# A change to a kernel

A Trainium2 kernel in raw Bass. Each change is traced through the code before it is run; then its result is given, and at the end why.

## The inputs

From the reference program:

~~~python
kernel_name = 'mk_early_fusion_embed_d1_tok_img1024_r4_f2f66d'
~~~

The reference program's inputs, by name, type and shape:

~~~text
x: float32 [32, 3, 96, 96]
x_txt: int32 [32, 77]
L0_tok_ln1_g: float32 [768]
L0_tok_ln1_b: float32 [768]
L0_tok_W_proj: float32 [768, 256]
L0_tok_b_proj: float32 [256]
L0_tok_ln2_g: float32 [256]
L0_tok_ln2_b: float32 [256]
L0_tok_cls_token: float32 [1, 1, 256]
L0_tok_pos_emb: float32 [1, 37, 256]
L0_txt_coeff_weight: float32 [50257, 4]
L0_txt_base_embed_weight: float32 [4, 256]
L0_txt_lang_bias: float32 [4, 256]
L0_attn_wq: float32 [256, 256]
L0_attn_wk: float32 [256, 256]
L0_attn_wv: float32 [256, 256]
L0_attn_wo: float32 [256, 256]
L0_ffn_gw1: float32 [64, 256]
L0_ffn_gb1: float32 [64]
L0_ffn_gw2: float32 [8, 64]
L0_ffn_gb2: float32 [8]
L0_ffn_qWm: float32 [256, 256]
L0_ffn_qU: float32 [8, 256, 16]
L0_ffn_qS: float32 [8, 16]
L0_ffn_qV: float32 [8, 16, 256]
L0_ffn_qb: float32 [256]
L0_ffn_kWm: float32 [256, 256]
L0_ffn_kU: float32 [8, 256, 16]
L0_ffn_kS: float32 [8, 16]
L0_ffn_kV: float32 [8, 16, 256]
L0_ffn_kb: float32 [256]
L0_ffn_vWm: float32 [256, 256]
L0_ffn_vU: float32 [8, 256, 16]
L0_ffn_vS: float32 [8, 16]
L0_ffn_vV: float32 [8, 16, 256]
L0_ffn_vb: float32 [256]
L0_ffn_oWm: float32 [256, 256]
L0_ffn_oU: float32 [8, 256, 16]
L0_ffn_oS: float32 [8, 16]
L0_ffn_oV: float32 [8, 16, 256]
L0_ffn_ob: float32 [256]
~~~

## The kernel

This version passes the check below. Parts that the changes do not touch are left out, as marked.

~~~python
from contextlib import ExitStack
import concourse.bass as bass
from concourse import mybir
F32 = mybir.dt.float32
BF16 = mybir.dt.bfloat16
I32 = mybir.dt.int32
U32 = mybir.dt.uint32
ALU = mybir.AluOpType
ACT = mybir.ActivationFunctionType
AX = mybir.AxisListType
B = 32
D = 256
KC = D // 128
HEADS, HD = 16, 16
HALF_HEADS = HEADS // 2
PATCH, CH, SIDE = 16, 3, 96
GRID = SIDE // PATCH
NP = GRID * GRID
PD = CH * PATCH * PATCH
PCH = PD // 128
TXT = 77
IMG = NP + 1
T = TXT + IMG
G = 4
GT = G * T
NG = B // G
NB = 4
GATHER_P = 112
GATHER_N = B * TXT // GATHER_P
E, R, GH = 8, 16, 64
ER = E * R
VW = 32
LN_EPS = 1e-5
DEN_EPS = 1e-6
Q_SCALE = HD ** -0.5
PROJ = ("q", "k", "v", "o")
PARTS = 3
ROWS = 6 * HD
class Event:
    def __init__(self, sem, per_group=1, unit=1, first=0, bias=0):
        self.sem, self.per_group, self.unit, self.first, self.bias = sem, per_group, unit, first, bias
    def of(self, it, shift):
        return self
    def wait(self, eng, it, shift, n, alone=None):
        j, base = it
        done = self.per_group * (base + shift - self.first) + n + 1
        v = self.unit * done + self.bias
        if j is None:
            if done > 0:
                eng.wait_ge(self.sem, v)
            return
        assert v > 0
        eng.wait_ge(self.sem, j * (2 * self.unit * self.per_group) + v)
        if alone is not None:
            eng.sem_inc(alone, 1)
class LayerEvent:
    def __init__(self, linear, mixture, per_group):
        self.events = (Event(linear, per_group), Event(mixture, per_group, first=NG))
    def of(self, it, shift):
        return self.events[is_mixture(it, shift)]
    def wait(self, eng, it, shift, n, alone=None):
        self.of(it, shift).wait(eng, it, shift, n, alone)
class ParityEvent:
    def __init__(self, sems, per_group):
        self.sems, self.per_group = sems, per_group
    def sem(self, it, shift):
        return self.sems[(it[1] + shift) % 2]
    def wait(self, eng, it, shift):
        j, base = it
        v = 16 * self.per_group * ((base + shift) // 2 + 1)
        if j is not None or v > 0:
            eng.wait_ge(self.sem(it, shift), v if j is None else j * (16 * self.per_group) + v)
def is_mixture(it, shift):
    return it[1] + shift >= NG
def sample(it, shift, s):
    j, base = it
    b = G * (base + shift - NG * is_mixture(it, shift)) + s
    return b if j is None else j * (2 * G) + b
def span(it, shift, n=G):
    b = sample(it, shift, 0)
    return slice(b, b + n) if isinstance(b, int) else bass.ds(b, n)
def slot(tensor, r):
    return r if tensor == 0 else PARTS - 1 - r
def run_iterations(eng, body):
    body((None, -2))
    body((None, -1))
    for first in (0, NG):
        with eng.Fori(0, (NG - 2) // 2) as j:
            body((j, first))
            body((j, first + 1))
        body((None, first + NG - 2))
        body((None, first + NG - 1))
def steps_of(it):
    found = []
    for name, *args in LINEAR_STEPS if it[1] < NG - 2 else MIXTURE_STEPS:
        if name == "S":
            shift = 1 if args[0] == G else 0
        elif name.endswith("+"):
            name, shift = name[:-1], 1
            if not is_mixture(it, shift):
                continue
        else:
            shift = GROUP_OF[name]
        group = it[1] + shift
        if it[0] is None and group >= 2 * NG or name in MIXTURE_ONLY and not is_mixture(it, shift):
            continue
        found.append((name, args, shift, it[0] is not None or group >= 0))
    return found
def embed(nc, ctx, A, k):
    with ExitStack() as c:
        def sb(name, shape, dt=F32):
            return c.enter_context(nc.sbuf_tensor(name, shape, dt))
        def sem(name):
            return c.enter_context(nc.semaphore(name))
        HB = B // 2
        PR = HB * GRID
# ... lines 117 to 157 left out
        psX = [c.enter_context(nc.psum_tensor(f"psX{n}", [128, 512], F32)) for n in range(4)]
        psY = [c.enter_context(nc.psum_tensor(f"psY{n}", [128, 512], F32)) for n in range(2)]
        psW = [c.enter_context(nc.psum_tensor(f"psW{n}", [128, 512], F32)) for n in range(2)]
        tok = nc.dram_tensor("tok_scratch", (B, IMG, D), F32).ap()
# ... lines 162 to 194 left out
        NCT = -(-GATHER_N // G)
        with nc.Block() as block:
            @block.sync
            def _(sp):
                for h in range(2):
                    for ch in range(CH):
                        sp.dma_start(ximg[h][:, ch].rearrange("p y x -> p (y x)"),
                                     A["x"][h * HB:(h + 1) * HB, ch].rearrange("b (h y) x -> b h (y x)", h=GRID)
                                     ).then_inc(x_loaded[h], 16)
                for ch in range(CH):
                    sp.dma_start(wraw[:, 2 * ch:2 * ch + 2],
                                 A["tok_W_proj"].rearrange("(h p c) e -> c p h e", c=CH, h=2)[ch]
                                 ).then_inc(tokw_loaded, 16)
                for t, name in ((g1, "tok_ln1_g"), (b1, "tok_ln1_b")):
                    sp.dma_start(t[:].rearrange("p (c h) -> p c h", c=CH),
                                 A[name].rearrange("(h p c) -> p c h", c=CH, h=2),
                                 allow_slow_non_contiguous=True).then_inc(tokw_loaded, 16)
                for t, name in ((bproj, "tok_b_proj"), (g2, "tok_ln2_g"), (b2, "tok_ln2_b")):
                    sp.dma_start(t[:], A[name].partition_broadcast(PR)).then_inc(tokc_loaded, 16)
                patch_pos = A["tok_pos_emb"][0, 1:IMG].rearrange("(h w) e -> h w e", h=GRID)
                sp.dma_start(pos[:], patch_pos.unsqueeze(0).broadcast_to([HB, GRID, GRID, D])
                             ).then_inc(tokc_loaded, 16)
                sp.dma_start(cls[:, 0], A["tok_cls_token"][0, 0].partition_broadcast(B)).then_inc(cls_loaded, 16)
                sp.dma_start(cls[:, 1], A["tok_pos_emb"][0, 0].partition_broadcast(B)).then_inc(cls_loaded, 16)
                sp.wait_ge(cls_ready, 1)
                sp.dma_start(tok[:, 0], cls_out[:]).then_inc(tok_stored, 16)
                for h in range(2):
                    sp.wait_ge(z_ready, h + 1)
                    sp.dma_start(tok[h * HB:(h + 1) * HB, 1:].rearrange("b (h w) e -> b h (w e)", h=GRID),
                                 y[:].rearrange("p w e -> p (w e)")).then_inc(tok_stored, 16)
                    sp.wait_ge(tok_stored, 16 * (h + 2))
                    sp.dma_start(k["hid"][TXT:T, h * HB:(h + 1) * HB],
                                 tok[h * HB:(h + 1) * HB].rearrange("b n e -> n b e")).then_inc(tok_loaded, 16)
                sp.wait_ge(tok_loaded, 32)
            @block.scalar
# ... lines 230 to 299 left out
            def _(pool):
                pool.dma_start(idx[:], A["x_txt"].rearrange("b t -> (b t)").rearrange("(p n) -> p n", p=GATHER_P)
                               ).then_inc(idx_loaded, 16)
                nc.gpsimd.memset(nhalf[:], -0.5).then_inc(const_ready, 1)
                nc.gpsimd.memset(lang[:], 0.0).then_inc(const_ready, 1)
                nc.gpsimd.memset(bscale[:], 0.1).then_inc(const_ready, 1)
                nc.gpsimd.memset(k["ident"][:], 0.0).then_inc(const_ready, 1)
                pool.wait_ge(const_ready, 4)
                nc.gpsimd.affine_select(out=k["ident"][:], in_=k["ident"][:], compare_op=ALU.not_equal, fill=1.0,
                                        base=0, pattern=[[-1, 128]], channel_multiplier=1).then_inc(const_ready, 1)
                nc.gpsimd.affine_select(out=bscale[:], in_=bscale[:], compare_op=ALU.is_ge, fill=float(D) ** 0.5,
                                        base=-NB, pattern=[[0, 1]], channel_multiplier=1).then_inc(const_ready, 1)
                pool.wait_ge(idx_loaded, 16)
                for n in range(GATHER_N):
                    nc.gpsimd.indirect_dma_start(
                        coef[:, n], None, A["txt_coeff_weight"],
                        bass.IndirectOffsetOnAxis(ap=idx[:, n:n + 1], axis=0)).then_inc(gathered, 16)
                nc.gpsimd.memset(k["mask"][:], 1.0).then_inc(const_ready, 1)
                nc.gpsimd.memset(k["lneps_half"][:], -0.5).then_inc(const_ready, 1)
                nc.gpsimd.memset(coefT[:], 1.0).then_inc(const_ready, 1)
                nc.gpsimd.memset(k["h1"][:], 1.0).then_inc(const_ready, 1)
                pool.wait_ge(const_ready, 10)
                nc.gpsimd.affine_select(out=k["mask"][0:TXT, 0:TXT], in_=k["mask"][0:TXT, 0:TXT],
                                        compare_op=ALU.is_ge, fill=0.0, base=0, pattern=[[1, TXT]],
                                        channel_multiplier=-1).then_inc(const_ready, 1)
                nc.gpsimd.affine_select(out=k["mask"][:, TXT:T], in_=k["mask"][:, TXT:T],
                                        compare_op=ALU.is_ge, fill=0.0, base=TXT, pattern=[[1, IMG]],
                                        channel_multiplier=-1).then_inc(const_ready, 1)
                pool.wait_ge(const_ready, 12)
                nc.gpsimd.affine_select(out=k["mask"][:, TXT:T], in_=k["mask"][:, TXT:T],
                                        compare_op=ALU.is_ge, fill=0.0, base=-TXT, pattern=[[0, IMG]],
                                        channel_multiplier=1).then_inc(const_ready, 1)
                nc.gpsimd.iota(k["iota"][:], pattern=[[1, E]], base=0, channel_multiplier=0).then_inc(const_ready, 1)
                pool.wait_ge(const_ready, 14)
                nc.gpsimd.tensor_copy(k["iotaf"][:], k["iota"][:]).then_inc(const_ready, 1)
                for p in range(2):
                    nc.gpsimd.memset(k[f"v_ext{p}"][:], 0.0).then_inc(const_ready, 1)
                pool.wait_ge(const_ready, 17)
                for p in range(2):
                    nc.gpsimd.memset(k[f"v_ext{p}"][:, :, :, HD:HD + 1], 1.0).then_inc(const_ready, 1)
                pool.wait_ge(const_ready, 19)
                for h in range(2):
                    pool.wait_ge(pst, 19 * h + 19)
                    nc.gpsimd.tensor_tensor(prs[:, h], pve[:, h], nhalf[:], ALU.pow).then_inc(prs_ready, 1)
                for h in range(2):
                    pool.wait_ge(yst, 13 * h + 13)
                    nc.gpsimd.tensor_tensor(yrs[:], yve[:], nhalf[:], ALU.pow).then_inc(yrs_ready, 1)
# ... lines 347 to 361 left out
                def patch_norm(h, ws=range(GRID)):
                    dve.wait_ge(prs_ready, h + 1)
                    for w in ws:
                        if h:
                            dve.wait_ge(xt_filled, 2 * (w + 1))
                        xs = ximg[h][:, :, :, w * PATCH:(w + 1) * PATCH]
                        nc.vector.tensor_scalar(patch[:, w].rearrange("p (c y x) -> p c y x", c=CH, y=PATCH), xs, pmv[:, h, w, 0:1], prs[:, h, w:w + 1],
                                                ALU.subtract, ALU.mult).then_inc(xnorm, 1)
# ... lines 370 to 474 left out
                def patch_transposes(n):
                    h, w = divmod(n, GRID)
                    pe.wait_ge(xnorm, n + 1)
                    for a in range(2):
                        if n >= 2:
                            pe.wait_ge(xt_ready, 2 * (n - 2) + a + 1)
                        for i in range(3):
                            mm = nc.tensor.transpose(psX[2 * (n % 2) + a][:, i * PR:(i + 1) * PR],
                                                     patch[:, w, (3 * a + i) * 128:(3 * a + i + 1) * 128],
                                                     ident[0:PR, 0:PR])
                        mm.then_inc(xt_filled, 1)
# ... lines 486 to 501 left out
                    if m >= 2:
                        pe.wait_ge(ct_ready, m - 1)
                    for i in range(min(G, GATHER_N - G * m)):
                        mm = nc.tensor.transpose(psW[m % 2][0:NB, i * GATHER_P:(i + 1) * GATHER_P],
                                                 coef[:, G * m + i], ident[0:GATHER_P, 0:GATHER_P])
                    mm.then_inc(ct_filled, 1)
                pe.wait_ge(ct_ready, NCT)
                pe.wait_ge(base_ready, 2)
                pe.wait_ge(y_ready, 2 * GRID)
                for n in range(B // 2):
                    if n >= 2:
                        pe.wait_ge(txt_ready, n - 1)
                    for i in range(2):
                        b = 2 * n + i
                        mm = nc.tensor.matmul(psY[n % 2][0:TXT, i * D:(i + 1) * D],
                                              coefT[:, b * TXT:(b + 1) * TXT], base5[:], start=True, stop=True)
                    mm.then_inc(txt_filled, 1)
LINEAR_STEPS = (
    ("LN",), ("AV", 0), ("V", 0), ("TN", 0), ("S", 1), ("LNX",), ("TC", 0), ("XT",), ("OUT", 0),
    ("AV", 1), ("QK", 0), ("TN", 1), ("S", 2), ("TC", 1), ("QK", 1), ("OUT", 1), ("P", 0),
    ("AV", 2), ("QK", 2), ("TN", 2), ("S", 3), ("D", 0), ("TC", 2), ("QK", 3), ("OUT", 2), ("P", 1),
    ("AV", 3), ("S", 4), ("TN", 3), ("PACK", 0), ("V", 1), ("D", 1), ("TC", 3), ("OUT", 3), ("PACK", 1),
)
MIXTURE_STEPS = (
    ("LN",), ("HB",), ("AV", 0), ("V", 0), ("TN", 0), ("D+", 1), ("S", 1), ("LNX",), ("TC", 0), ("OV", 0), ("XT",),
    ("PACK+", 1), ("OUT", 0),
    ("AV", 1), ("G", 0), ("TN", 1), ("S", 2), ("G", 1), ("TC", 1), ("V", 1), ("OV", 1), ("M", 0), ("OUT", 1),
    ("AV", 2), ("G", 2), ("XV", 0), ("TN", 2), ("S", 3), ("M", 1), ("TC", 2), ("XV", 1), ("OV", 2), ("M", 2),
    ("OUT", 2),
    ("M", 3), ("AV", 3), ("QK", 0), ("TN", 3), ("MT",), ("QK", 1), ("TC", 3), ("XV", 2), ("P", 0), ("OV", 3),
    ("QK", 2), ("D", 0), ("OUT", 3), ("PACK", 0), ("QK", 3), ("S", 4), ("P", 1), ("STORE",),
)
GROUP_OF = dict(LN=2, LNX=2, XT=2, QK=2, P=2, D=2, PACK=2, G=2, XV=2, V=1, M=1, MT=1, HB=1,
                AV=0, TN=0, TC=0, OV=0, OUT=0, STORE=0)
MIXTURE_ONLY = ("HB", "G", "XV", "M", "MT", "OV", "STORE")
def attention(nc, A, k, out):
    with ExitStack() as c:
        def sb(name, shape, dt=F32):
            return c.enter_context(nc.sbuf_tensor(f"a_{name}", shape, dt))
        def psum(name, shape):
            return c.enter_context(nc.psum_tensor(f"a_{name}", shape, F32))
        def sem(name):
            return c.enter_context(nc.semaphore(f"a_{name}"))
        def event(name, per_group=1, unit=1, first=0, bias=0):
            return Event(sem(name), per_group, unit, first, bias)
        def layer_event(name, per_group):
            return LayerEvent(sem(f"{name}_lin"), sem(f"{name}_mix"), per_group)
        hid, ident = k["hid"], k["ident"]
        v_ext = [k["v_ext0"], k["v_ext1"]]
# ... lines 551 to 564 left out
        ctxt = sb("ctxt", [T, HEADS, HD])
        ctxT = sb("ctxT", [128, KC, T])
        pooled = sb("pooled", [128, KC, G])
        top = sb("top", [G, 8])
# ... lines 569 to 580 left out
        xvs_v = [sb(f"xvs_v{p}", [128, GT]) for p in range(2)]
        xvo = sb("xvo", [128, T])
        mrow = sb("mrow", [T, HEADS, G])
        mneg = sb("mneg", [HEADS * G, T])
        mparts = sb("mparts", [HEADS * G, PARTS, T], BF16)
        psS = psum("psS", [128, 4, 512])
        psA = [psum(f"psA{n}", [128, 512]) for n in range(2)]
        psO = psum("psO", [128, 512])
        psN = psum("psN", [128, 512])
        scratch = [[nc.dram_tensor(f"{n}_scratch{p}", (PARTS, HD, HALF_HEADS, KC, GT), BF16).ap()
                    for p in range(2)] for n in "qk"]
# ... lines 592 to 611 left out
        def mixture_event(name, per_group=1, unit=1):
            return event(name, per_group, unit, NG)
# ... lines 614 to 618 left out
        xv_filled, xvs_ready = mixture_event("xv_filled", 3), mixture_event("xvs_ready", 3)
        ov_filled, xvo_ready = mixture_event("ov_filled", G), mixture_event("xvo_ready", G)
        m_filled, max_done = mixture_event("m_filled", 2 * G), mixture_event("max_done", 2 * G)
        mt_filled, mneg_ready = mixture_event("mt_filled"), mixture_event("mneg_ready")
        mpart, mpacked = mixture_event("mpart", 4), mixture_event("mpacked", 3, 16)
        hob_ready, stores = mixture_event("hob_ready"), mixture_event("stores", 2, 16)
        def pair(p):
            return psS[0:T, 2 * p:2 * p + 2, 0:GT].rearrange("p a (h t) -> p a h t", h=G)
        def buffer(it, sh):
            return (it[1] + sh) % 2
        class Ring:
            def __init__(self):
                self.turn = 1
            def take(self):
                self.turn = 1 - self.turn
                return self.turn
        def body_of(part, ring=None):
            def body(it):
                for name, args, sh, live in steps_of(it):
                    if name in part:
                        part[name](it, sh, live, *args)
                    elif ring is not None and name in USES_RING:
                        for _ in range(USES_RING[name]):
                            ring.take()
            return body
        USES_RING = dict(XT=KC, QK=1, V=1, MT=1, G=1, XV=1)
        with nc.Block() as block:
            @block.tensor
            def _(pe):
                occupant = {}
                ring = Ring()
                def fill(it, bank, event_, shift, n):
                    if bank in occupant:
                        ev, sh, m = occupant[bank]
                        ev.wait(pe, it, sh, m)
                    occupant[bank] = (event_, shift, n)
                def next_a(it, event_, shift, n):
                    a = ring.take()
                    fill(it, ("A", a), event_, shift, n)
                    return psA[a]
                def accumulate(ps, *products):
                    for n, (lhsT, rhs) in enumerate(products):
                        mm = nc.tensor.matmul(ps, lhsT, rhs, start=(n == 0), stop=(n == len(products) - 1))
                    return mm
                def XT(it, sh, live):
                    for kc in range(KC):
                        ps = next_a(it, xnT_ready, sh, kc)
                        if not live:
                            continue
                        if kc == 0:
                            xn_ready.wait(pe, it, sh, G - 1)
                        for s in range(G):
                            mm = nc.tensor.transpose(ps[:, s * T:(s + 1) * T],
                                                     xn[:, s, kc * 128:(kc + 1) * 128], ident[0:T, 0:T])
                        mm.then_inc(xt_filled.sem, 1)
                def QK(it, sh, live, n):
                    mix = is_mixture(it, sh)
                    ps = next_a(it, qx_ready if mix else qk_relu, sh, n)
                    if not live:
                        return
                    tensor, cc = divmod(n, KC)
# ... lines 680 to 685 left out
                    if mix:
                        if cc == 0:
                            xvs_ready.wait(pe, it, sh, tensor)
                        products.append((k["uT_" + name][:, cols], xvs[tensor][:]))
                    accumulate(ps[:, 0:GT], *products).then_inc(qk_filled.sem, 1)
                def V(it, sh, live, n):
                    mix = is_mixture(it, sh)
                    ps = next_a(it, v_ready, sh, n)
                    if not live:
                        return
                    w, x = k["mT_v" if mix else "lw_v"], xnT[buffer(it, sh)]
                    if mix:
                        xvs_ready.wait(pe, it, sh, 2)
                    for i in range(2):
                        cols = slice((2 * n + i) * T, (2 * n + i + 1) * T)
                        products = [(x[:, kc, cols], w[:, kc]) for kc in range(KC)]
                        if mix:
                            products.append((xvs_v[buffer(it, sh)][:, cols], k["uT_v"][:]))
                        mm = accumulate(ps[0:T, i * D:(i + 1) * D], *products)
                    mm.then_inc(v_filled.sem, 1)
                def heads(it, sh, s, rows, stationary, moving, filled, p):
                    par = buffer(it, sh)
                    cols = slice(s * T, (s + 1) * T)
                    for n in range(8 * p, 8 * p + 8):
                        mm = nc.tensor.matmul(psS[0:T, n // G, (n % G) * T:(n % G + 1) * T],
                                              stationary[par][0:rows, n, cols], moving[par][0:rows, n, cols],
                                              start=True, stop=True)
                    mm.then_inc(filled.sem, 1)
                def S(it, sh, live, s):
                    s %= G
                    mix = is_mixture(it, sh)
                    for p in range(2):
                        fill(it, ("S", p), probs_ready, sh, 2 * s + p)
                        if not live:
                            continue
                        if s == 0 and p == 0:
                            if mix:
                                mpacked.wait(pe, it, sh, 2)
                                if it[0] is None:
                                    pe.wait_ge(init_pool, 3)
                            else:
                                packed[0].wait(pe, it, sh)
                                packed[1].wait(pe, it, sh)
                        heads(it, sh, s, ROWS + PARTS if mix else ROWS, pack[1], pack[0], s_filled, p)
                def M(it, sh, live, s):
                    for p in range(2):
                        fill(it, ("S", p), max_done, sh, 2 * s + p)
                        if s == 0 and p == 0:
                            packed[0].wait(pe, it, sh)
                            packed[1].wait(pe, it, sh)
                        heads(it, sh, s, ROWS, pack[0], pack[1], m_filled, p)
                def MT(it, sh, live):
                    ps = next_a(it, mneg_ready, sh, 0)
                    max_done.wait(pe, it, sh, 2 * G - 1, alone=passed["pe"])
                    nc.tensor.transpose(ps[0:HEADS * G, 0:T], mrow[:].rearrange("p h b -> p (h b)"),
                                        ident[0:T, 0:T]).then_inc(mt_filled.sem, 1)
                def G_(it, sh, live, n):
                    if n == 0:
                        ps = next_a(it, h1_ready, sh, 0)
                        pool_ready.wait(pe, it, sh, 0)
                        accumulate(ps[0:GH, 0:G], *((k["gw1T"][:, kc], pooled[:, kc]) for kc in range(KC))
                                   ).then_inc(h1_filled.sem, 1)
                    elif n == 1:
# ... lines 749 to 752 left out
                    else:
                        ps = next_a(it, cT_ready, sh, 3)
                        gate.wait(pe, it, sh, 8, alone=passed["pe"])
                        nc.tensor.transpose(ps[:, 0:G], gwide[:].rearrange("p e r -> p (e r)"), ident[0:G, 0:G]
                                            ).then_inc(gt_filled.sem, 1)
                def XV(it, sh, live, n):
                    ps = next_a(it, xvs_ready, sh, n)
                    w, x = k["vT_" + PROJ[n]], xnT[buffer(it, sh)]
                    accumulate(ps[:, 0:GT], *((w[:, kc], x[:, kc]) for kc in range(KC))).then_inc(xv_filled.sem, 1)
                def AV(it, sh, live, s):
                    fill(it, "O", avT_ready, sh, s)
                    if not live:
                        return
                    if s % 2 == 0:
                        v_ready.wait(pe, it, sh, s // 2)
                    for p in range(2):
                        probs_ready.wait(pe, it, sh, 2 * s + p)
                        for n in range(8 * p, 8 * p + 8):
                            h = (n % KC) * HALF_HEADS + n // KC
                            mm = nc.tensor.matmul(psO[VW * (h % 4):VW * (h % 4 + 1), (h // 4) * T:(h // 4 + 1) * T],
                                                  v_ext[buffer(it, sh)][:, s, h], probs[s % 2][:, n],
                                                  start=True, stop=True, skip_group_check=True)
                    mm.then_inc(av_filled.sem, 1)
                def TN(it, sh, live, s):
                    fill(it, "N", ctx_ready, sh, s)
                    if live:
                        avT_ready.wait(pe, it, sh, s)
                        for n in range(4):
                            mm = nc.tensor.transpose(psN[0:T, n * 128:(n + 1) * 128], avT[:, n], ident[:])
                        mm.then_inc(tn_filled.sem, 1)
                def TC(it, sh, live, s):
                    fill(it, "N", ctxT_ready, sh, 2 * s + 1)
                    if live:
                        for kc in range(KC):
                            mm = nc.tensor.transpose(
                                psN[:, kc * T:(kc + 1) * T],
                                ctxt[:, kc * HALF_HEADS:(kc + 1) * HALF_HEADS].rearrange("p h d -> p (h d)"),
                                ident[0:T, 0:T])
                        mm.then_inc(tc_filled.sem, 1)
                def OV(it, sh, live, s):
                    fill(it, "O", xvo_ready, sh, s)
                    ctxT_ready.wait(pe, it, sh, 2 * s + 1)
                    accumulate(psO[:, 0:T], *((k["vT_o"][:, kc], ctxT[:, kc]) for kc in range(KC))
                               ).then_inc(ov_filled.sem, 1)
                def OUT(it, sh, live, s):
                    mix = is_mixture(it, sh)
                    fill(it, "O", res_ready, sh, s)
                    if not live:
                        return
                    ctxT_ready.wait(pe, it, sh, 2 * s + 1)
                    w = k["mT_o" if mix else "lw_o"]
                    products = [(ctxT[:, kc], w[:, kc]) for kc in range(KC)]
                    if mix:
                        products.append((xvo[:], k["uT_o"][:]))
                    accumulate(psO[0:T, 0:D], *products).then_inc(out_filled.sem, 1)
                run = body_of(dict(XT=XT, QK=QK, V=V, S=S, M=M, MT=MT, G=G_, XV=XV, AV=AV, TN=TN, TC=TC, OV=OV,
                                   OUT=OUT))
                def body(it):
                    for bank, (ev, sh, n) in occupant.items():
                        occupant[bank] = (ev, sh - 1, n)
                    run(it)
                run_iterations(pe, body)
            @block.scalar
            def _(act):
                ring = Ring()
                def XT(it, sh, live):
                    for kc in range(KC):
                        ps = psA[ring.take()]
                        if live:
                            xt_filled.wait(act, it, sh, kc)
                            nc.scalar.activation(xnT[buffer(it, sh)][:, kc], ps[:, 0:GT], ACT.Copy
                                                 ).then_inc(xnT_ready.sem, 1)
                def QK(it, sh, live, n):
                    ps = psA[ring.take()]
                    if not live:
                        return
                    tensor, cc = divmod(n, KC)
                    qk_filled.wait(act, it, sh, n)
                    if cc == 0:
                        p3_ready[tensor].wait(act, it, sh - 1, 0)
                    if is_mixture(it, sh):
                        nc.scalar.activation(qx[tensor][:, cc], ps[:, 0:GT], ACT.Identity,
                                             bias=k["bias_qs" if tensor == 0 else "bias_k"][:, cc:cc + 1],
# ... lines 836 to 844 left out
                def P(it, sh, live, tensor):
                    if live:
                        qx_ready.wait(act, it, sh, KC * tensor + KC - 1)
                        stored[tensor].wait(act, it, sh - 1, 0)
                        nc.scalar.activation(parts[tensor][:, slot(tensor, 0)], qx[tensor][:], ACT.Copy
                                             ).then_inc(p1_ready.sem, 1)
                def D_(it, sh, live, tensor):
                    if live and (tensor == 1 or not is_mixture(it, sh)):
                        r_ready[tensor].wait(act, it, sh, 0)
                        nc.scalar.activation(parts[tensor][:, slot(tensor, 1)], qx[tensor][:], ACT.Copy
                                             ).then_inc(p2_ready[tensor].of(it, sh).sem, 1)
                def V(it, sh, live, n):
                    ps = psA[ring.take()]
                    if live:
                        v_filled.wait(act, it, sh, n)
                        nc.scalar.activation(
                            v_ext[buffer(it, sh)][:, 2 * n:2 * n + 2, :, 0:HD],
                            ps[0:T].rearrange("p (b h d) -> p b h d", b=2, h=HEADS), ACT.Copy
                        ).then_inc(v_ready.sem, 1)
                def S(it, sh, live, s):
                    s %= G
                    if not (live and is_mixture(it, sh)):
                        return
                    for p in range(2):
                        s_filled.wait(act, it, sh, 2 * s + p)
                        nc.scalar.activation(
                            probs[s % 2][:, 8 * p:8 * p + 8].rearrange("p (a h) t -> p a h t", a=2),
                            pair(p), ACT.Exp).then_inc(probs_ready.of(it, sh).sem, 1)
                def MT(it, sh, live):
                    ps = psA[ring.take()]
                    mt_filled.wait(act, it, sh, 0)
                    if it[0] is not None or not it[1] + sh == NG:
                        mpart.wait(act, it, sh - 1, 3)
                    nc.scalar.activation(mneg[:], ps[0:HEADS * G, 0:T], ACT.Copy, scale=-1.0
                                         ).then_inc(mneg_ready.sem, 1)
                def G_(it, sh, live, n):
                    ps = psA[ring.take()]
                    if n == 0:
                        h1_filled.wait(act, it, sh, 0)
                        nc.scalar.activation(k["h1"][0:GH], ps[0:GH, 0:G], ACT.Relu, bias=k["gb1"][:, 0:1],
                                             scale=1.0 / T).then_inc(h1_ready.sem, 1)
                    if n == 1:
                        gate.wait(act, it, sh, 1)
                        nc.scalar.activation(gexp[:], gdiff[:], ACT.Exp).then_inc(gexp_ready.sem, 1)
                def AV(it, sh, live, s):
                    if live:
                        av_filled.wait(act, it, sh, s)
                        nc.scalar.activation(avT[:].rearrange("p g t -> p (g t)"), psO[:, 0:GT], ACT.Copy
                                             ).then_inc(avT_ready.sem, 1)
                def TC(it, sh, live, s):
                    if live:
                        tc_filled.wait(act, it, sh, s)
                        for kc in range(KC):
                            src = psN[:, kc * T:(kc + 1) * T]
                            if is_mixture(it, sh):
                                nc.scalar.activation(ctxT[:, kc], src, ACT.Identity, bias=k["bias_v"][:, kc:kc + 1]
                                                     ).then_inc(ctxT_ready.sem, 1)
                            else:
                                nc.scalar.activation(ctxT[:, kc], src, ACT.Copy).then_inc(ctxT_ready.sem, 1)
                act.sem_inc(ctxT_ready.sem, 1)
                nc.scalar.mul(k["bias_qs"][:], k["bias_q"][:], Q_SCALE).then_inc(init_act, 1)
                act.wait_ge(init_act, 1)
                run_iterations(act, body_of(dict(XT=XT, QK=QK, P=P, D=D_, V=V, S=S, MT=MT, G=G_, AV=AV, TC=TC), ring))
            @block.vector
            def _(dve):
                ring = Ring()
                def LN(it, sh, live):
                    if not live:
                        return
                    for s in range(G):
                        nc.vector.bn_stats(stat[:, s], hid[:, sample(it, sh, s)]).then_inc(ln_stats.sem, 1)
                    ln_stats.wait(dve, it, sh, G - 1, alone=passed["dve"])
                    for s in range(G):
                        nc.vector.bn_aggr(mv[:, s], stat[:, s]).then_inc(ln_aggr.sem, 1)
                    ln_aggr.wait(dve, it, sh, G - 1)
                    nc.vector.tensor_scalar(ve[:], mv[:, :, 1], LN_EPS, None, ALU.add).then_inc(ln_var.sem, 1)
                def LNX(it, sh, live):
                    if not live:
                        return
                    xt_filled.wait(dve, it, sh - 1, KC - 1)
                    ln_rstd.wait(dve, it, sh, 0)
                    for s in range(G):
                        nc.vector.tensor_scalar(xn[:, s], hid[:, sample(it, sh, s)], mv[:, s, 0:1], rstd[:, s:s + 1],
                                                ALU.subtract, ALU.mult).then_inc(xn_ready.sem, 1)
                def QK(it, sh, live, n):
                    ring.take()
                    if live and not is_mixture(it, sh):
                        tensor, cc = divmod(n, KC)
                        q = qx[tensor][:, cc]
                        qk_relu.wait(dve, it, sh, n)
                        nc.vector.scalar_tensor_tensor(q, q, 1.0, relu[n % 2][:], ALU.min, ALU.add
                                                       ).then_inc(qx_ready.of(it, sh).sem, 1)
                def P(it, sh, live, tensor):
                    if tensor == 1 and is_mixture(it, sh):
                        p1_ready.wait(dve, it, sh, tensor)
                        nc.vector.tensor_tensor(qx[1][:], qx[1][:], parts[1][:, slot(1, 0)], ALU.subtract
                                                ).then_inc(r_ready[1].of(it, sh).sem, 1)
                def D_(it, sh, live, tensor):
                    if not is_mixture(it, sh):
                        return
                    if tensor == 0:
                        r_ready[0].wait(dve, it, sh, 0)
                        nc.vector.tensor_copy(parts[0][:, slot(0, 1)], qx[0][:]
                                              ).then_inc(p2_ready[0].of(it, sh).sem, 1)
                    else:
                        p2_ready[1].wait(dve, it, sh, 0)
                        nc.vector.tensor_tensor(parts[1][:, slot(1, 2)], qx[1][:], parts[1][:, slot(1, 1)],
                                                ALU.subtract).then_inc(p3_ready[1].of(it, sh).sem, 1)
                def S(it, sh, live, s):
                    s %= G
                    if not live or is_mixture(it, sh):
                        return
                    for p in range(2):
                        s_filled.wait(dve, it, sh, 2 * s + p)
                        nc.vector.tensor_tensor(
                            probs[s % 2][:, 8 * p:8 * p + 8].rearrange("p (a h) t -> p a h t", a=2), pair(p),
                            k["mask"][:].unsqueeze(1).unsqueeze(1).broadcast_to([T, 2, G, T]), ALU.mult
                        ).then_inc(probs_ready.of(it, sh).sem, 1)
                def M(it, sh, live, s):
                    for p in range(2):
                        m_filled.wait(dve, it, sh, 2 * s + p)
                        nc.vector.tensor_reduce(mrow[:, 8 * p:8 * p + 8, s].rearrange("p (a h) -> p a h", a=2),
                                                pair(p), AX.X, ALU.max).then_inc(max_done.sem, 1)
                def MT(it, sh, live):
                    ring.take()
                    mneg_ready.wait(dve, it, sh, 0)
                    if it[0] is not None or not it[1] + sh == NG:
                        mpacked.wait(dve, it, sh - 1, 2)
                    nc.vector.tensor_copy(mparts[:, 0], mneg[:]).then_inc(mpart.sem, 1)
                    mpart.wait(dve, it, sh, 0)
                    nc.vector.tensor_tensor(mneg[:], mneg[:], mparts[:, 0], ALU.subtract).then_inc(mpart.sem, 1)
                    mpart.wait(dve, it, sh, 1)
                    nc.vector.tensor_copy(mparts[:, 1], mneg[:]).then_inc(mpart.sem, 1)
                    mpart.wait(dve, it, sh, 2)
                    nc.vector.tensor_tensor(mparts[:, 2], mneg[:], mparts[:, 1], ALU.subtract).then_inc(mpart.sem, 1)
                def G_(it, sh, live, n):
                    ps = psA[ring.take()]
                    if n == 0:
                        xnT_ready.wait(dve, it, sh, KC - 1)
# ... lines 984 to 990 left out
                    else:
                        gt_filled.wait(dve, it, sh, 0)
                        for i in range(4):
                            nc.vector.tensor_scalar(cT[:, i, span(it, sh)], ps[:, 0:G], k["svals"][:, i:i + 1], None,
                                                    ALU.mult).then_inc(cT_ready.sem, 1)
                def XV(it, sh, live, n):
                    ps = psA[ring.take()]
                    dst = xvs[n] if n < 2 else xvs_v[buffer(it, sh)]
                    xv_filled.wait(dve, it, sh, n)
                    if n == 0:
                        cT_ready.wait(dve, it, sh, 3)
                    nc.vector.tensor_tensor(
                        dst[:].rearrange("p (b t) -> p b t", b=G), ps[:, 0:GT].rearrange("p (b t) -> p b t", b=G),
                        cT[:, n, span(it, sh)].unsqueeze(2).broadcast_to([128, G, T]), ALU.mult
                    ).then_inc(xvs_ready.sem, 1)
                def TN(it, sh, live, s):
                    if not live:
                        return
                    tn_filled.wait(dve, it, sh, s)
                    ps = psN[0:T].rearrange("p (h w) -> p h w", w=VW)
                    nc.vector.tensor_scalar(den[:], ps[:, :, HD], 0.0 if is_mixture(it, sh) else DEN_EPS, None,
                                            ALU.add).then_inc(den_ready.sem, 1)
                    den_ready.wait(dve, it, sh, s)
                    nc.vector.reciprocal(rden[:], den[:]).then_inc(rden_ready.sem, 1)
                    rden_ready.wait(dve, it, sh, s)
                    nc.vector.tensor_tensor(ctxt[:], ps[:, :, 0:HD], rden[:].unsqueeze(2).broadcast_to([T, HEADS, HD]),
                                            ALU.mult).then_inc(ctx_ready.sem, 1)
                def OV(it, sh, live, s):
                    b = sample(it, sh, s)
                    ov_filled.wait(dve, it, sh, s)
                    nc.vector.tensor_scalar(xvo[:], psO[:, 0:T],
                                            cT[:, 3, slice(b, b + 1) if it[0] is None else bass.ds(b, 1)],
                                            None, ALU.mult).then_inc(xvo_ready.sem, 1)
                def OUT(it, sh, live, s):
                    if live:
                        hb = hid[:, sample(it, sh, s)]
                        out_filled.wait(dve, it, sh, s)
                        if is_mixture(it, sh) and s == 0:
                            hob_ready.wait(dve, it, sh, 0)
                        nc.vector.tensor_tensor(hb, psO[0:T, 0:D], hb, ALU.add).then_inc(res_ready.sem, 1)
                dve.sem_inc(res_ready.sem, 1)
                run_iterations(dve, body_of(dict(LN=LN, LNX=LNX, QK=QK, P=P, D=D_, S=S, M=M, MT=MT, G=G_, XV=XV,
                                                 TN=TN, OV=OV, OUT=OUT), ring))
            @block.gpsimd
            def _(pool):
                def LN(it, sh, live):
                    if live:
                        ln_var.wait(pool, it, sh, 0)
                        nc.gpsimd.tensor_tensor(rstd[:], ve[:], k["lneps_half"][:], ALU.pow).then_inc(ln_rstd.sem, 1)
                def P(it, sh, live, tensor):
                    if live and (tensor == 0 or not is_mixture(it, sh)):
                        p1_ready.wait(pool, it, sh, tensor)
                        nc.gpsimd.tensor_tensor(qx[tensor][:], qx[tensor][:], parts[tensor][:, slot(tensor, 0)],
                                                ALU.subtract).then_inc(r_ready[tensor].of(it, sh).sem, 1)
                def D_(it, sh, live, tensor):
                    if live and (tensor == 0 or not is_mixture(it, sh)):
                        p2_ready[tensor].wait(pool, it, sh, 0)
                        nc.gpsimd.tensor_tensor(parts[tensor][:, slot(tensor, 2)], qx[tensor][:],
                                                parts[tensor][:, slot(tensor, 1)], ALU.subtract
                                                ).then_inc(p3_ready[tensor].of(it, sh).sem, 1)
                def G_(it, sh, live, n):
                    if n != 1:
                        return
                    def chained(e, ins):
                        ins.then_inc(gate.sem, 1)
                        gate.wait(pool, it, sh, e, alone=passed["pool"])
                    top_ready.wait(pool, it, sh, 1, alone=passed["pool"])
                    chained(0, nc.gpsimd.tensor_copy(topf[:], topi[:, 0:2]))
                    chained(1, nc.gpsimd.tensor_tensor(gdiff[:], top[:, 1:2], top[:, 0:1], ALU.subtract))
                    gexp_ready.wait(pool, it, sh, 0, alone=passed["pool"])
                    chained(2, nc.gpsimd.tensor_scalar(gden[:], gexp[:], 1.0, None, ALU.add))
                    chained(3, nc.gpsimd.tensor_tensor(gval[:, 0:1], gden[:], minus1[:], ALU.pow))
                    chained(4, nc.gpsimd.tensor_tensor(gval[:, 1:2], gexp[:], gval[:, 0:1], ALU.mult))
                    for i in range(2):
                        chained(5 + i, nc.gpsimd.tensor_scalar(
                            gsel[:, i], k["iotaf"][:], topf[:, i:i + 1], gval[:, i:i + 1], ALU.is_equal, ALU.mult))
                    chained(7, nc.gpsimd.tensor_tensor(gates[:], gsel[:, 0], gsel[:, 1], ALU.add))
                    chained(8, nc.gpsimd.tensor_copy(gwide[:], gates[:].unsqueeze(2).broadcast_to([G, E, R])))
                def HB(it, sh, live):
                    hg = hid[:, span(it, sh)]
                    xn_ready.wait(pool, it, sh, G - 1)
                    nc.gpsimd.tensor_tensor(hg, hg, k["ob"][:].unsqueeze(1).broadcast_to([T, G, D]), ALU.add
                                            ).then_inc(hob_ready.sem, 1)
                for p in range(2):
                    nc.gpsimd.memset(pack[1][p][ROWS:ROWS + PARTS], 1.0).then_inc(init_pool, 1)
                    pool.wait_ge(init_pool, p + 1)
                nc.gpsimd.memset(minus1[:], -1.0).then_inc(init_pool, 1)
                pool.wait_ge(init_pool, 3)
                run_iterations(pool, body_of(dict(LN=LN, P=P, D=D_, G=G_, HB=HB)))
            @block.sync
            def _(sp):
                def PACK(it, sh, live, n):
                    if not live:
                        return
                    par, done = buffer(it, sh), packed[n].sem(it, sh)
                    p3_ready[n].wait(sp, it, sh, 0, alone=passed["sp"])
                    sp.dma_start(scratch[n][par].rearrange("r d h c t -> (d h) r (c t)"),
                                 parts[n][:].rearrange("p r c t -> p r (c t)")).then_inc(stored[n].sem, 16)
                    s_filled.wait(sp, it, sh - 2, 2 * G - 1, alone=passed["sp"])
                    stored[n].wait(sp, it, sh, 0, alone=passed["sp"])
                    src = scratch[n][par].rearrange("r d h c t -> (r d) (h c t)")
                    dst = pack[n][par][:].rearrange("p h t -> p (h t)")
                    first = 0 if n == 0 else HD
                    sp.dma_start(dst[0:3 * HD], src).then_inc(done, 16)
                    sp.dma_start(dst[3 * HD:5 * HD], src[first:first + 2 * HD]).then_inc(done, 16)
                    sp.dma_start(dst[5 * HD:6 * HD], src[2 * first:2 * first + HD]).then_inc(done, 16)
                def MT(it, sh, live):
                    mpart.wait(sp, it, sh, 3, alone=passed["sp"])
                    for r in range(PARTS):
                        sp.dma_start(pack[0][buffer(it, sh)][ROWS + r:ROWS + r + 1].rearrange("p h t -> p (h t)"),
                                     mparts[:, r]).then_inc(mpacked.sem, 16)
                def STORE(it, sh, live):
                    res_ready.wait(sp, it, sh, G - 1, alone=passed["sp"])
                    bs = span(it, sh)
                    sp.dma_start(out[bs, IMG:T].rearrange("b t d -> t b d"), hid[0:TXT, bs]).then_inc(stores.sem, 16)
                    sp.dma_start(out[bs, 0:IMG].rearrange("b t d -> t b d"), hid[TXT:T, bs]).then_inc(stores.sem, 16)
                run_iterations(sp, body_of(dict(PACK=PACK, MT=MT, STORE=STORE)))
                sp.wait_ge(stores.sem, 16 * 2 * NG)
def program(nc, A, out):
    with ExitStack() as c:
        k = {}
        def keep(name, shape, dt=F32):
            k[name] = c.enter_context(nc.sbuf_tensor(name, shape, dt))
# ... lines 1114 to 1138 left out
def kernel(**inputs):
# ... lines 1140 to 1144 left out
    for name, value in inputs.items():
        a = np.ascontiguousarray(value)
        arrays[f"in_{name}"] = a
        aps[name.removeprefix("L0_")] = nc.dram_tensor(f"in_{name}", a.shape, mybir.dt.from_np(a.dtype),
                                                       kind="ExternalInput").ap()
    out = nc.dram_tensor("out", (B, T, D), F32, kind="ExternalOutput").ap()
# ... lines 1151 to 1153 left out
~~~

## The check

Each version is built for the chip and then run in the instruction-level simulator with its race detector on. The run must end, and the outputs must be finite and agree with the reference within bounds. A version can fail by a data race, a semaphore race, a deadlock, NaN or inf, wrong values, a read of memory that it has not written, or a refusal by the build. The simulator fills memory that was never written with NaN and refuses most reads of bytes that still belong to an earlier tile. The race detector takes semaphore waits and drains, with what follows from them, as order. Queue order serves between TensorE's matmuls and transposes, except in the row-tile case below; on another engine it does not order a compute instruction's write after an earlier compute instruction's read, whatever the distance. It also counts as data races, when nothing orders them, two engines on one PSUM bank and 32-partition quadrant, reads included; two matmuls from different row tiles of one tiling mode into one bank and quadrant; and two Pool instructions in which different Q7 cores both read or both write the same 16 partitions, the cores being counted from each operand's start partition. A wait on an engine's compute instruction covers its earlier compute instructions. Most reads of SBUF or PSUM bytes last written under another tensor's name are refused, padding included.

## Change 1, to the kernel above

~~~diff
--- before.py
+++ after.py
@@ -93,7 +93,7 @@
 def steps_of(it):
     found = []
     for name, *args in LINEAR_STEPS if it[1] < NG - 2 else MIXTURE_STEPS:
-        if name == "S":
+        if name in ("S", "SX"):
             shift = 1 if args[0] == G else 0
         elif name.endswith("+"):
             name, shift = name[:-1], 1
@@ -517,19 +517,23 @@
                                               coefT[:, b * TXT:(b + 1) * TXT], base5[:], start=True, stop=True)
                     mm.then_inc(txt_filled, 1)
 LINEAR_STEPS = (
-    ("LN",), ("AV", 0), ("V", 0), ("TN", 0), ("S", 1), ("LNX",), ("TC", 0), ("XT",), ("OUT", 0),
-    ("AV", 1), ("QK", 0), ("TN", 1), ("S", 2), ("TC", 1), ("QK", 1), ("OUT", 1), ("P", 0),
-    ("AV", 2), ("QK", 2), ("TN", 2), ("S", 3), ("D", 0), ("TC", 2), ("QK", 3), ("OUT", 2), ("P", 1),
-    ("AV", 3), ("S", 4), ("TN", 3), ("PACK", 0), ("V", 1), ("D", 1), ("TC", 3), ("OUT", 3), ("PACK", 1),
+    ("LN",),
+    ("AV", 0), ("S", 1), ("SX", 1, 0), ("TN", 0), ("V", 0), ("LNX",), ("TC", 0), ("SX", 1, 1), ("V", 1),
+    ("AV", 1), ("S", 2), ("SX", 2, 0), ("TN", 1), ("OUT", 0), ("XT",), ("TC", 1), ("SX", 2, 1), ("QK", 0),
+    ("AV", 2), ("S", 3), ("SX", 3, 0), ("TN", 2), ("OUT", 1), ("QK", 1), ("TC", 2), ("SX", 3, 1), ("P", 0), ("QK", 2),
+    ("AV", 3), ("S", 4), ("SX", 4, 0), ("TN", 3), ("OUT", 2), ("D", 0), ("SX", 4, 1), ("PACK", 0), ("TC", 3),
+    ("QK", 3), ("P", 1), ("OUT", 3), ("D", 1), ("PACK", 1),
 )
 MIXTURE_STEPS = (
-    ("LN",), ("HB",), ("AV", 0), ("V", 0), ("TN", 0), ("D+", 1), ("S", 1), ("LNX",), ("TC", 0), ("OV", 0), ("XT",),
-    ("PACK+", 1), ("OUT", 0),
-    ("AV", 1), ("G", 0), ("TN", 1), ("S", 2), ("G", 1), ("TC", 1), ("V", 1), ("OV", 1), ("M", 0), ("OUT", 1),
-    ("AV", 2), ("G", 2), ("XV", 0), ("TN", 2), ("S", 3), ("M", 1), ("TC", 2), ("XV", 1), ("OV", 2), ("M", 2),
-    ("OUT", 2),
-    ("M", 3), ("AV", 3), ("QK", 0), ("TN", 3), ("MT",), ("QK", 1), ("TC", 3), ("XV", 2), ("P", 0), ("OV", 3),
-    ("QK", 2), ("D", 0), ("OUT", 3), ("PACK", 0), ("QK", 3), ("S", 4), ("P", 1), ("STORE",),
+    ("LN",), ("HB",), ("D+", 1), ("PACK+", 1),
+    ("AV", 0), ("S", 1), ("SX", 1, 0), ("TN", 0), ("V", 0), ("LNX",), ("TC", 0), ("SX", 1, 1), ("XT",), ("OV", 0),
+    ("AV", 1), ("S", 2), ("SX", 2, 0), ("TN", 1), ("G", 0), ("OUT", 0), ("V", 1), ("TC", 1), ("G", 1), ("SX", 2, 1),
+    ("M", 0), ("OV", 1),
+    ("AV", 2), ("S", 3), ("SX", 3, 0), ("TN", 2), ("OUT", 1), ("G", 2), ("XV", 0), ("TC", 2), ("SX", 3, 1),
+    ("M", 1), ("XV", 1), ("OV", 2), ("M", 2), ("QK", 0),
+    ("AV", 3), ("M", 3), ("TN", 3), ("OUT", 2), ("QK", 1), ("TC", 3), ("MT",), ("P", 0), ("XV", 2), ("OV", 3),
+    ("QK", 2), ("D", 0), ("OUT", 3), ("PACK", 0), ("QK", 3), ("S", 4), ("SX", 4, 0), ("SX", 4, 1), ("P", 1),
+    ("STORE",),
 )
 GROUP_OF = dict(LN=2, LNX=2, XT=2, QK=2, P=2, D=2, PACK=2, G=2, XV=2, V=1, M=1, MT=1, HB=1,
                 AV=0, TN=0, TC=0, OV=0, OUT=0, STORE=0)
@@ -790,9 +794,9 @@
                                 ident[0:T, 0:T])
                         mm.then_inc(tc_filled.sem, 1)
                 def OV(it, sh, live, s):
-                    fill(it, "O", xvo_ready, sh, s)
+                    fill(it, "N", xvo_ready, sh, s)
                     ctxT_ready.wait(pe, it, sh, 2 * s + 1)
-                    accumulate(psO[:, 0:T], *((k["vT_o"][:, kc], ctxT[:, kc]) for kc in range(KC))
+                    accumulate(psN[:, 0:T], *((k["vT_o"][:, kc], ctxT[:, kc]) for kc in range(KC))
                                ).then_inc(ov_filled.sem, 1)
                 def OUT(it, sh, live, s):
                     mix = is_mixture(it, sh)
@@ -861,11 +865,9 @@
                             v_ext[buffer(it, sh)][:, 2 * n:2 * n + 2, :, 0:HD],
                             ps[0:T].rearrange("p (b h d) -> p b h d", b=2, h=HEADS), ACT.Copy
                         ).then_inc(v_ready.sem, 1)
-                def S(it, sh, live, s):
+                def SX(it, sh, live, s, p):
                     s %= G
-                    if not (live and is_mixture(it, sh)):
-                        return
-                    for p in range(2):
+                    if live and is_mixture(it, sh):
                         s_filled.wait(act, it, sh, 2 * s + p)
                         nc.scalar.activation(
                             probs[s % 2][:, 8 * p:8 * p + 8].rearrange("p (a h) t -> p a h t", a=2),
@@ -904,7 +906,7 @@
                 act.sem_inc(ctxT_ready.sem, 1)
                 nc.scalar.mul(k["bias_qs"][:], k["bias_q"][:], Q_SCALE).then_inc(init_act, 1)
                 act.wait_ge(init_act, 1)
-                run_iterations(act, body_of(dict(XT=XT, QK=QK, P=P, D=D_, V=V, S=S, MT=MT, G=G_, AV=AV, TC=TC), ring))
+                run_iterations(act, body_of(dict(XT=XT, QK=QK, P=P, D=D_, V=V, SX=SX, MT=MT, G=G_, AV=AV, TC=TC), ring))
             @block.vector
             def _(dve):
                 ring = Ring()
@@ -950,11 +952,9 @@
                         p2_ready[1].wait(dve, it, sh, 0)
                         nc.vector.tensor_tensor(parts[1][:, slot(1, 2)], qx[1][:], parts[1][:, slot(1, 1)],
                                                 ALU.subtract).then_inc(p3_ready[1].of(it, sh).sem, 1)
-                def S(it, sh, live, s):
+                def SX(it, sh, live, s, p):
                     s %= G
-                    if not live or is_mixture(it, sh):
-                        return
-                    for p in range(2):
+                    if live and not is_mixture(it, sh):
                         s_filled.wait(dve, it, sh, 2 * s + p)
                         nc.vector.tensor_tensor(
                             probs[s % 2][:, 8 * p:8 * p + 8].rearrange("p (a h) t -> p a h t", a=2), pair(p),
@@ -1018,7 +1018,7 @@
                 def OV(it, sh, live, s):
                     b = sample(it, sh, s)
                     ov_filled.wait(dve, it, sh, s)
-                    nc.vector.tensor_scalar(xvo[:], psO[:, 0:T],
+                    nc.vector.tensor_scalar(xvo[:], psN[:, 0:T],
                                             cT[:, 3, slice(b, b + 1) if it[0] is None else bass.ds(b, 1)],
                                             None, ALU.mult).then_inc(xvo_ready.sem, 1)
                 def OUT(it, sh, live, s):
@@ -1029,7 +1029,7 @@
                             hob_ready.wait(dve, it, sh, 0)
                         nc.vector.tensor_tensor(hb, psO[0:T, 0:D], hb, ALU.add).then_inc(res_ready.sem, 1)
                 dve.sem_inc(res_ready.sem, 1)
-                run_iterations(dve, body_of(dict(LN=LN, LNX=LNX, QK=QK, P=P, D=D_, S=S, M=M, MT=MT, G=G_, XV=XV,
+                run_iterations(dve, body_of(dict(LN=LN, LNX=LNX, QK=QK, P=P, D=D_, SX=SX, M=M, MT=MT, G=G_, XV=XV,
                                                  TN=TN, OV=OV, OUT=OUT), ring))
             @block.gpsimd
             def _(pool):
~~~

### Trace

1. The diff, hunk by hunk.
 - `steps_of`: "SX" gets the shift rule of "S" (shift 1 when `args[0] == G`).
 - `LINEAR_STEPS`: reordered. `OUT s` moves after `AV s+1` and `TN s+1`, V 1 moves early, and SX steps (s, p) are added.
 - `MIXTURE_STEPS`: likewise. `D+`/`PACK+` go to the top; OUT 0, 1, 2 follow TN 1, 2, 3; OUT 3 follows OV 3, QK 2, D 0.
 - PE `OV`: its bank changes from "O"/`psO` to "N"/`psN`; events `xvo_ready`, `ov_filled` stay.
 - ACT and DVE `S` become `SX` with explicit p; both `body_of` tables follow.
 - DVE `OV`: reads `psN[:, 0:T]` into `xvo`.

2. SX arguments. `("SX", 4, 0)` gives `args[0] == 4 == G`, shift 1, and `s %= G` gives 0, matching `("S", 4)`. The wait is `s_filled` at 2*s + p and the increment is `probs_ready`, as before. Each sample has p = 0 and p = 1 in order in both lists, so counts stay 8 per group. PE alone implements "S" and only ACT/DVE implement "SX". The counts balance.

3. The psA ring. Linear takes V 1+1, XT 2, QK 4 = 8, even. Mixture takes V 2, XT 2, G 3, XV 3, QK 4, MT 1 = 15; a loop trip of two bodies takes 30. At it[1] = 6, MT (group 7) is skipped on every engine by `steps_of`, giving 14. PE, ACT and DVE read the same list, and absent steps are taken by `USES_RING`. The last two takes of a body are QK 2 and QK 3 in both lists, so loop entry and loop wrap agree. SX takes none.

4. Do the probs buffers survive the split? SX(1,p) writes `probs[1]`, last read by AV 3 of the previous body. It waits on `s_filled` of S 1, which PE issues after that AV 3. SX(2,p) writes `probs[0]` after S 2, which follows AV 0. SX(4,p) follows S 4, which follows AV 2. AV waits on `probs_ready` 2*s + p for each p. `fill(it, ("S", p), ...)` still guards psS. The waits close it.

5. Could the new order deadlock? Linear: PE goes AV 0, S 1, TN 0. S 1 needs `probs_ready` of the earlier sample, already posted; TN 0 needs `avT_ready` from ACT; DVE does SX(1,0) after S 1 and then TN 0. ACT P 0 needs `qx_ready` 1 from DVE QK 1; DVE reaches it after OUT 1, whose PE instruction precedes QK 1. Later, D 0 needs Pool's P 0, and PACK 0 needs D 0 and S 3 only. Mixture: `D+` 1 needs P 1 of the previous body. G 1 needs the Pool chain and `gexp_ready`; ACT reaches G 1 after TC 1, which PE issues just before G 1. M 0 needs ACT SX(2,1), which follows G 1. MT needs M 3. S 4 needs `mpacked`, issued by SP MT before PACK 0. No cycle is found in these; the G waits in omitted lines are not judged.

6. The one-buffer intermediates. `ctxT` is rewritten by ACT TC s+1 after `tc_filled`. PE places OUT 0 before TC 1, OUT 1 before TC 2, OUT 2 before TC 3, and OUT 3 before the next body's TC 0. `ctxt` is rewritten after `tn_filled` of s+1, which PE issues after TC s. V 1 writes the `v_ext` of group it+1, a different parity from AV's. These are ordered.

7. Bank "O" now holds only AV and OUT. Mixture sequence: AV 0, AV 1, OUT 0, AV 2, OUT 1, AV 3, OUT 2, OUT 3. Each `fill` waits on the preceding `avT_ready` or `res_ready`, so psO contents are guarded.

8. Bank "N" now holds TN, TC, OV. Within a body, OV s waits on `ctxT_ready` 2*s + 1, and TN s+1 waits on `xvo_ready` s. At the wrap of the mixture loop the traced occupant comes from it[1] = 7, where OV was skipped: it is TC 3's `ctxT_ready`, while the true occupant is OV 3. Can TN 0 overwrite psN while DVE reads it for OV 3? AV 0 comes first on PE and its `fill` waits on `res_ready` 3, posted by DVE OUT 3, which follows DVE OV 3. That wait covers earlier DVE instructions, so the bank is safe there.

9. `xvo` itself. PE `OUT` in a mixture has `products.append((xvo[:], k["uT_o"][:]))` and waits only through `fill(it, "O", res_ready, sh, s)` and `ctxT_ready.wait(pe, it, sh, 2 * s + 1)`. Before, OV occupied "O", so OUT's `fill` waited on `xvo_ready` s. Moving OV to "N" takes that wait away from OUT. What replaces it?
 - OUT 0: after OV 0 PE runs TN 1, whose `fill` "N" waits on `xvo_ready` 0. Closed.
 - OUT 1: TN 2 waits on `xvo_ready` 1. Closed.
 - OUT 2: TN 3 waits on `xvo_ready` 2. Closed.
 - OUT 3: PE runs TC 3, MT, XV 2, OV 3, QK 2, OUT 3. No "N" fill lies between OV 3 and OUT 3.

10. Does another wait order DVE OV 3 before PE OUT 3? OUT 3's "O" occupant is OUT 2: it waits on `res_ready` 2, and DVE runs OUT 2 before MT, XV 2 and OV 3, so this proves nothing about OV 3. `ctxT_ready` 7 comes from ACT TC 3, which precedes OV 3. QK 2 takes the bank held by MT and waits on `mneg_ready`, from ACT; it also waits on `xvs_ready` 1 (XV 1, earlier on DVE). The ring order QK 0, QK 1, MT, XV 2, QK 2 confirms this. Lines 680 to 685 of QK are left out and are not guessed at. DVE OV 3 itself waits on `ov_filled` 3 and then writes `xvo`. Nothing printed makes PE wait for that write.

11. The reverse direction: DVE OV s+1 writes `xvo` after `ov_filled` s+1, which PE issues after OUT s, including OUT 2 before OV 3. That side closes. The open pair is the OV 3 write against the OUT 3 read, in every mixture group, starting at it[1] = 8. The Trainium skill's architecture page says engines run in parallel and synchronize only through semaphores, so program position gives no order here.

12. Forecast. The step lists show no hang, and the other moved reads are guarded. The lost `xvo_ready` wait leaves an unordered SBUF write and read of `xvo` for sample 3, absent from the ordering on every schedule. A stale `xvo` could also give wrong values, but the race detector should report the unordered pair first.

Verdict before the run: it fails with a data race (chance of passing: 4 in 100).

### Result

The version failed with a data race.

~~~text
RaceCondition: Single-core race (core 0)
WRITE(a_xvo) without proper synchronization with prior op READ(a_xvo) which is PE instruction #2124, but this WRITE is only synchronized with PE instructions through #2118.
Prior Instruction I-2621 :  PE Matmult out=[dt.float32@a_psO_set:[[512, 114], [1, 256]]] in=[dt.float32@uT_o_set:[[256, 128], [1, 256]], dt.float32@a_xvo_set:[[114, 128], [1, 114]]] start_tensor_calc=False stop_tensor_calc=True tile_size=(128, 128) tile_position=(0, 0)  update:S[a_out_filled]++1
Current Instruction I-5156 : DVE TensorScalarPtr out=[dt.float32@a_xvo_set:[[114, 128], [1, 114]]] in=[dt.float32@a_psN_set:[[512, 128], [1, 114]], dt.float32@a_cT_set:R[DVE_tmp_5161][[128, 128], [1, 1]]] op0=AluOpType.mult reverse0=False op1=AluOpType.bypass reverse1=False apply_transpose=False is_tensor_scalar_addr=False is_scalar_tensor_tensor=False is_tensor_tensor_scan=False negate_second_output=False  update:S[a_xvo_ready]++1
~~~

## Trying a fix

Step 9 found this fault. The message shows it from the other side: PE #2124 is the `xvo` read in `OUT`, DVE I-5156 is `OV`'s write, ordered only through PE #2118. `OUT` needs its own `xvo_ready` wait; returning `OV` to `psO` would undo the bank change.

~~~diff
--- before.py
+++ after.py
@@ -808,4 +808,5 @@
                     products = [(ctxT[:, kc], w[:, kc]) for kc in range(KC)]
                     if mix:
+                        xvo_ready.wait(pe, it, sh, s)
                         products.append((xvo[:], k["uT_o"][:]))
                     accumulate(psO[0:T, 0:D], *products).then_inc(out_filled.sem, 1)
~~~

PE now waits for sample s's `xvo` write before any `OUT` matmul. DVE reaches `OV` 3 before its own `OUT` 3, and `ov_filled` 3 is posted before PE's new wait, so no cycle appears. The event counts 4 per group and 8 per loop trip, matching `OV`. The next `xvo` write already follows `OUT` through `ov_filled`. The remaining risk is a later fault hidden by this one, in the reordered steps or left-out lines. Chance of passing: 85 in 100.

The patched version passed the check.

The pass confirms that the simulator's check accepts the order added before mixture `OUT` matmuls; nothing was run on a chip. The patch cures the fault. For samples 0 to 2 the wait repeats an order that TN's fill already gives. For sample 3 it gives up the overlap of `OUT`'s two `ctxT` products with the `xvo` write. A wait between those products and the `xvo` product would also serve.

## Why change 1 failed

The rule comes from the code and from the Trainium skill's architecture page: engines synchronize only through semaphores. Before the change `OV` was the "O" occupant just before `OUT`, so `OUT`'s own `fill(it, "O", res_ready, sh, s)` waited on `xvo_ready`; a bank wait thus protected the SBUF tensor too. A chip could read stale `xvo` and give wrong values (not run).

The trace in hindsight. The forecast was right, by the real cause. Steps 9 and 10 decided it, and both hold. Recounted: the mixture ring takes 15, and 14 at it[1] = 6; `probs_ready` counts 8 per group; QK 2 takes the bank that MT held. Step 11 closes the order of OUT s before OV s+1; the message's write-after-read wording does not contradict it, because by steps 9 and 11 the read that ran first can only be OUT 3's own. Step 10 set aside QK's left-out lines, and step 5 the left-out G waits. The race report settles the first, since a wait there on DVE's OV 3 would have ordered the pair; the patched version's pass settles the second for the simulator's check.

To carry over. When a producer moves to another PSUM bank, list each consumer that was ordered only by the old bank's occupant wait, and check every sample for a replacement, the last one above all, since no later step of the new bank need stand before its consumer.
